# A change to a kernel

A Trainium2 kernel in raw Bass. Each change is traced through the code before it is run; then its result is given, and at the end why.

## The inputs

The reference program's inputs, by name, type and shape:

~~~text
x: float32 [1, 128, 256]
ctx_1024: float32 [1, 12544, 256]
L0_attn_w_attn: float32 [256, 768]
L0_attn_b_attn: float32 [768]
L0_attn_w_proj: float32 [256, 256]
L0_attn_b_proj: float32 [256]
L0_ffn_W: float32 [256, 256]
L0_ffn_b: float32 [256]
L0_ffn_V_r: float32 [256, 32]
L0_ffn_C: float32 [256, 32]
~~~

## The kernel

This version passes the check below. Lines that stand in the diff are not repeated here, as marked.

~~~python
from contextlib import ExitStack
import concourse.bass as bass
from concourse import mybir
F32 = mybir.dt.float32
F32R = mybir.dt.float32r
BF16 = mybir.dt.bfloat16
ALU = mybir.AluOpType
ACT = mybir.ActivationFunctionType
AX_X = mybir.AxisListType.X
P = 128
NHEAD = 16
EPS = 1e-5
MASKED = -1e30
STEP = 4
SLOTS = 8
RING = STEP * SLOTS
LAG = 3
SPLITS = 5
PROBS = 4
ENDING = 2
def perceiver_kernel(nc, x, ctx_rows, ctx_cols, w_qk, b_qk, w_v, b_v, w_proj, b_proj,
                     w_ffn, b_ffn, v_r, c_t, out):
    T, D = x.shape
    DC = D // P
    TILES = ctx_rows.shape[1] // D
    STEPS = -(-TILES // STEP)
    HD = D // NHEAD
    GROUPS = 4
# ... lines 29 to 36 stand in the diff
        return min(STEP, TILES - s * STEP)
    with ExitStack() as ctx:
        def sb(name, shape, dt=F32):
            return ctx.enter_context(nc.sbuf_tensor(name, shape, dt))
        def psum(name, shape):
            return ctx.enter_context(nc.psum_tensor(name, shape, F32))
        def sem(name):
# ... lines 44 to 50 stand in the diff
        normed = sb("normed", [P, D])
        normed_t = sb("normed_t", [P, DC, P])
        query_t = sb("query_t", [P, DC, P])
        bn = sb("bn", [P, 9])
        mean_var = sb("mean_var", [P, 2])
        minus_half = sb("minus_half", [P, 1])
        rstd = sb("rstd", [P, 1])
        rows_ring = sb("rows_ring", [P, RING, D])
        cols_ring = sb("cols_ring", [P, RING, DC, P])
        neg_max = sb("neg_max", [P, 2, STEP])
        sums = sb("sums", [P, 2, STEP])
        inv_sums = sb("inv_sums", [P, 2, STEP])
        probs = sb("probs", [P, PROBS, 2, STEP, P], F32R)
        rows_split = sb("rows_split", [P, SPLITS, STEP, 2, D], F32R)
        ident = sb("ident", [P, P])
        ident_bf = sb("ident_bf", [P, P], BF16)
# ... lines 67 to 72 stand in the diff
        bqk_sb = sb("bqk_sb", [P, 2 * DC])
        wv_sb = sb("wv_sb", [P, DC, D])
        bv_sb = sb("bv_sb", [1, D])
        wproj_sb = sb("wproj_sb", [P, DC, D])
# ... lines 77 to 110 stand in the diff
        stats_ready = sem("stats_ready")
        rstd_ready = sem("rstd_ready")
        normed_ready = sem("normed_ready")
        turned = sem("turned")
        turn_copied = sem("turn_copied")
        turn_copied_first = sem("turn_copied_first")
        scores_ready = sem("scores_ready")
        max_ready = sem("max_ready")
        exps_ready = sem("exps_ready")
        inverted = sem("inverted")
        probs_high = sem("probs_high")
        probs_ready = sem("probs_ready")
        rows_high = sem("rows_high")
        rows_ready = sem("rows_ready")
        summed = sem("summed")
        x1_ready = sem("x1_ready")
        x1_bias_ready = sem("x1_bias_ready")
        x2_ready = sem("x2_ready")
        x2_bias_ready = sem("x2_bias_ready")
        q_ready = sem("q_ready")
        k_ready = sem("k_ready")
        v_ready = sem("v_ready")
        q_copied = sem("q_copied")
        k_copied = sem("k_copied")
        parity_ready = sem("parity_ready")
        v_copied = sem("v_copied")
        head_scores_ready = sem("head_scores_ready")
        head_max_ready = sem("head_max_ready")
        shifted_ready = sem("shifted_ready")
        head_exp_ready = sem("head_exp_ready")
# ... lines 141 to 161 stand in the diff
            sp.dma_start(x0[:], x).then_inc(x_landed, 16)
            def load_cols(s):
                slot, n = s % SLOTS, tiles_of(s)
                if s >= SLOTS:
                    sp.wait_ge(scores_ready, s - SLOTS + 1)
                sp.dma_start(cols_ring[:, slot * STEP:slot * STEP + n].rearrange("p t c e -> p (t c e)"),
                             ctx_cols[:, s * STEP * D:(s * STEP + n) * D]).then_inc(cols_landed[slot], 16)
            def load_rows(s):
                slot, n = s % SLOTS, tiles_of(s)
                if s >= SLOTS:
                    sp.wait_ge(rows_ready, s - SLOTS + 1)
                sp.dma_start(rows_ring[:, slot * STEP:slot * STEP + n].rearrange("p t d -> p (t d)"),
                             ctx_rows[:, s * STEP * D:(s * STEP + n) * D]).then_inc(rows_landed[slot], 16)
            load_cols(0)
            load_cols(1)
            load_rows(0)
            for s in range(2, STEPS):
                load_cols(s)
                load_rows(s - 1)
            load_rows(STEPS - 1)
            for dst, src in weights:
                sp.dma_start(dst[:], src).then_inc(weights_landed, 16)
            sp.wait_ge(x3_ready, 1)
            sp.dma_start(out, x3[:]).then_inc(out_stored, 16)
            sp.wait_ge(out_stored, 16)
        @block.gpsimd
        def _(pool):
            pool.memset(ident[:], 0.0).then_inc(pool_step, 1)
            pool.memset(ident_bf[:], 0.0).then_inc(pool_step, 1)
            pool.memset(mask[:], 0.0).then_inc(pool_step, 1)
# ... lines 192 to 198 stand in the diff
            pool.affine_select(out=ident_bf[:], in_=ident_bf[:], compare_op=ALU.not_equal, fill=1.0, base=0,
                               pattern=[[-1, P]], channel_multiplier=1).then_inc(consts_ready, 1)
            pool.affine_select(out=mask[:], in_=mask[:], compare_op=ALU.is_ge, fill=MASKED, base=0,
                               pattern=[[-1, P]], channel_multiplier=1).then_inc(consts_ready, 1)
            pool.affine_select(out=in_head[:], in_=in_head[:], compare_op=ALU.is_ge, fill=0.0, base=0,
                               pattern=[[-HD, P // HD]], channel_multiplier=1).then_inc(pool_step, 1)
            pool.wait_ge(pool_step, 5)
            pool.affine_select(out=in_head[:], in_=in_head[:], compare_op=ALU.is_ge, fill=0.0, base=HD - 1,
                               pattern=[[HD, P // HD]], channel_multiplier=-1).then_inc(consts_ready, 1)
            pool.wait_ge(consts_ready, NCONSTS)
            def inverse_std(n):
# ... lines 210 to 225 stand in the diff
                for c in range(DC):
                    pe.wait_ge(normed_ready, DC * n + c + 1)
                    pe.transpose(turn[c][:, 0:P], normed[:, c * P:(c + 1) * P], ident[:]).then_inc(turned, 1)
            def score(s):
                n, slot = tiles_of(s), s % SLOTS
                into = scores[s % len(scores)]
                pe.wait_ge(cols_landed[slot], 16 * (s // SLOTS + 1))
                if s >= len(scores):
                    pe.wait_ge(probs_ready, s - len(scores) + 1)
                for t in range(n):
                    for c in range(DC):
                        last = pe.matmul(into[:, t * P:(t + 1) * P], cols_ring[:, slot * STEP + t, c, :],
                                         query_t[:, c, :], start=(c == 0), stop=(c == DC - 1))
                last.then_inc(scores_ready, 1)
            def weigh(s):
                n, b, pb = tiles_of(s), s % SPLITS, s % PROBS
                pe.wait_ge(rows_ready, s + 1)
                pe.wait_ge(probs_ready, s + 1)
                for t in range(n):
                    if s < STEPS - ENDING:
                        pe.matmul(weighted[:], probs[:, pb, 0, t, :],
                                  rows_split[:, b, t].rearrange("p i d -> p (i d)"),
                                  start=(s == 0 and t == 0), stop=False, skip_group_check=True)
                        last = pe.matmul(weighted[:, 0:D], probs[:, pb, 1, t, :], rows_split[:, b, t, 0, :],
                                         start=False, stop=(s == STEPS - ENDING - 1 and t == n - 1),
                                         skip_group_check=True)
                    else:
                        for i in range(2):
                            pe.matmul(weighted_end[:, 0:D], probs[:, pb, 0, t, :], rows_split[:, b, t, i, :],
                                      start=(s == STEPS - ENDING and t == 0 and i == 0), stop=False,
                                      skip_group_check=True)
                        last = pe.matmul(weighted_end[:, 0:D], probs[:, pb, 1, t, :], rows_split[:, b, t, 0, :],
                                         start=False, stop=(s == STEPS - 1 and t == n - 1), skip_group_check=True)
                last.then_inc(summed, 1)
            def keep_warm(count, into=turn[0][:]):
                for _ in range(count):
                    pe.matmul(into, warm[:, 0:P], warm[:, 0:into.shape[-1]], start=True, stop=True)
            def mask_scores(j):
                pe.matmul(head_scores[j][:], ident_bf[:], mask[:].unsqueeze(1).to_broadcast([P, HM, P]),
                          start=True, stop=False, skip_group_check=True)
            pe.wait_ge(warm_ready, 1)
            keep_warm(WARM_START)
            pe.wait_ge(consts_ready, NCONSTS)
            mask_scores(2)
            mask_scores(3)
            keep_warm(WARM_X)
            turn_normed(0)
            pe.wait_ge(turn_copied, 1)
            pe.wait_ge(turn_copied_first, 1)
            for s in range(STEPS + LAG):
                if s < STEPS:
                    score(s)
                if s >= LAG:
# ... lines 279 to 292 stand in the diff
                last.then_inc(q_ready if n < DC else k_ready, 1)
            def values(c):
# ... lines 295 to 353 stand in the diff
                act.wait_ge(turned, DC * n + 1)
                act.copy(dst[:, 0, :], turn[0][:, 0:P]).then_inc(turn_copied_first, 1)
            def split_rows(s):
                n, slot, b = tiles_of(s), s % SLOTS, s % SPLITS
                act.wait_ge(rows_landed[slot], 16 * (s // SLOTS + 1))
                if s >= SPLITS:
                    act.wait_ge(summed, s - SPLITS + 1)
                act.copy(rows_split[:, b, 0:n, 0, :], rows_ring[:, slot * STEP:slot * STEP + n, :])\
                   .then_inc(rows_high, 1)
            def exponents(s):
                n, b, on = tiles_of(s), s % 2, scores[s % len(scores)]
                act.wait_ge(max_ready, s + 1)
                if s >= 2:
                    act.wait_ge(inverted, s - 1)
                for t in range(n):
                    last = act.activation(on[:, t * P:(t + 1) * P], on[:, t * P:(t + 1) * P], ACT.Exp,
                                          bias=neg_max[:, b, t:t + 1], accum_out=sums[:, b, t:t + 1])
                last.then_inc(exps_ready, 1)
            copy_turn(0, query_t)
# ... lines 373 to 408 stand in the diff
            def link(ins):
# ... lines 410 to 429 stand in the diff
            dve.memset(warm[:], 0.0).then_inc(warm_ready, 1)
            dve.memset(bn[:, 6:8], 0.0).then_inc(eps_ready, 1)
# ... lines 432 to 438 stand in the diff
                dve.wait_ge(exps_ready, s + 1)
                dve.reciprocal(inv_sums[:, b, 0:n], sums[:, b, 0:n]).then_inc(inverted, 1)
            def maximum(s):
                n, b = tiles_of(s), s % 2
                dve.wait_ge(scores_ready, s + 1)
                if s >= 2:
                    dve.wait_ge(exps_ready, s - 1)
                dve.tensor_reduce(neg_max[:, b, 0:n],
                                  scores[s % len(scores)][:, 0:n * P].rearrange("p (t q) -> p t q", q=P),
                                  AX_X, ALU.max, negate=True).then_inc(max_ready, 1)
            def normalize(s):
                n, b, pb, on = tiles_of(s), s % 2, s % PROBS, scores[s % len(scores)]
                if s >= PROBS:
                    dve.wait_ge(summed, s - PROBS + 1)
                dve.wait_ge(inverted, s + 1)
                dve.tensor_tensor(probs[:, pb, 0, 0:n, :], on[:, 0:n * P].rearrange("p (t q) -> p t q", q=P),
                                  inv_sums[:, b, 0:n].unsqueeze(2).to_broadcast([P, n, P]),
                                  ALU.mult).then_inc(probs_high, 1)
                dve.wait_ge(probs_high, s + 1)
                for t in range(n):
                    last = dve.scalar_tensor_tensor(probs[:, pb, 1, t, :], on[:, t * P:(t + 1) * P],
                                                    inv_sums[:, b, t:t + 1], probs[:, pb, 0, t, :].bitcast(F32),
                                                    ALU.mult, ALU.subtract)
                last.then_inc(probs_ready, 1)
            for s in range(STEPS + 1):
                if s >= 1:
                    invert(s - 1)
                if s < STEPS:
                    maximum(s)
                if s >= 1:
                    normalize(s - 1)
            dve.wait_ge(consts_ready, NCONSTS)
            dve.tensor_reduce(parity[:], in_head[:].rearrange("p (h e) -> p e h", e=2), AX_X, ALU.add)\
               .then_inc(parity_ready, 1)
            dve.wait_ge(weights_landed, 16 * len(weights))
            dve.wait_ge(summed, STEPS - ENDING)
            link(dve.tensor_tensor(x0[:], weighted[:, D:2 * D], x0[:], ALU.add))
            link(dve.tensor_tensor(x0[:], weighted[:, 0:D], x0[:], ALU.add))
# ... lines 477 to 492 stand in the diff
                   .then_inc(exp_t_copied[j], 1)
# ... lines 494 to 527 stand in the diff
            dve.scalar_tensor_tensor(x3[:], ffn_ps[:, 0:D], rstd[:, 0:1], x2_bias[:], ALU.mult, ALU.add)\
               .then_inc(x3_ready, 1)
def kernel(**inputs):
    import numpy as np
    import concourse.bacc as bacc
    from concourse import mybir as mb
    from concourse.bass_utils import run_bass_kernel_spmd
    x = np.asarray(inputs["x"])[0]
    context = np.asarray(inputs["ctx_1024"])[0]
    w_attn = np.asarray(inputs["L0_attn_w_attn"])
    b_attn = np.asarray(inputs["L0_attn_b_attn"])
    D = x.shape[1]
# ... lines 540 to 545 stand in the diff
        "ctx_rows": tiles.transpose(1, 0, 2, 3).reshape(P, TILES * D),
# ... lines 547 to 559 stand in the diff
    nc = bacc.Bacc("TRN2", target_bir_lowering=False, num_devices=1)
    args = [nc.dram_tensor(name, a.shape, mb.dt.from_np(a.dtype), kind="ExternalInput").ap()
            for name, a in arrays.items()]
    out = nc.dram_tensor("out_dram", x.shape, mb.dt.from_np(x.dtype), kind="ExternalOutput").ap()
    perceiver_kernel(nc, *args, out)
    result = run_bass_kernel_spmd(nc, [arrays], core_ids=[0])
    return result.results[0]["out_dram"][None]
~~~

## The check

Each version is built for the chip and then run in the instruction-level simulator with its race detector on. The run must end, and the outputs must be finite and agree with the reference within bounds. A version can fail by a data race, a semaphore race, a deadlock, NaN or inf, wrong values, a read of memory that it has not written, or a refusal by the build. The simulator fills memory that was never written with NaN and refuses most reads of bytes that still belong to an earlier tile. The race detector takes semaphore waits and drains, with what follows from them, as order. Queue order serves between TensorE's matmuls and transposes, except in the row-tile case below; on another engine it does not order a compute instruction's write after an earlier compute instruction's read, whatever the distance. It also counts as data races, when nothing orders them, two engines on one PSUM bank and 32-partition quadrant, reads included; two matmuls from different row tiles of one tiling mode into one bank and quadrant; and two Pool instructions in which different Q7 cores both read or both write the same 16 partitions, the cores being counted from each operand's start partition. A wait on an engine's compute instruction covers its earlier compute instructions. Most reads of SBUF or PSUM bytes last written under another tensor's name are refused, padding included.

## Change 1, to the kernel above

~~~diff
--- before.py
+++ after.py
@@ -29,8 +29,7 @@
     HM = NHEAD // GROUPS
     def head_of(j, m):
         return (m // 2) * (NHEAD // DC) + 2 * j + m % 2
-    R = v_r.shape[-1]
-    HA = HD + 1
+    R = v_r.shape[0]
     SCALE = float(HD) ** -0.5
     assert T == P
     def tiles_of(s):
@@ -44,7 +43,6 @@
             return ctx.enter_context(nc.semaphore(name))
         x0 = sb("x0", [P, D])
         x1 = sb("x1", [P, D])
-        x2 = sb("x2", [P, D])
         x1_bias = sb("x1_bias", [P, D])
         x2_bias = sb("x2_bias", [P, D])
         x3 = sb("x3", [P, D])
@@ -67,6 +65,7 @@
         mask = sb("mask", [P, P], BF16)
         warm = sb("warm", [P, 512], BF16)
         ones = sb("ones", [1, P])
+        ones_pad = sb("ones_pad", [P, 2, 32])
         in_head = sb("in_head", [P, P // HD])
         parity = sb("parity", [P, 2])
         wqk_sb = sb("wqk_sb", [P, DC, 2 * DC, P])
@@ -77,34 +76,44 @@
         bproj_sb = sb("bproj_sb", [P, D])
         wffn_sb = sb("wffn_sb", [P, DC, D])
         bffn_sb = sb("bffn_sb", [P, D])
-        vr_sb = sb("vr_sb", [P, DC, R])
+        vr_sb = sb("vr_sb", [R, DC, P])
         ct_sb = sb("ct_sb", [R, D])
         q_t = sb("q_t", [P, DC, P])
         k_t = sb("k_t", [P, DC, 2, P])
-        v_ones = sb("v_ones", [P, NHEAD, HA])
+        bq_scaled = sb("bq_scaled", [P, DC])
+        v_pad = sb("v_pad", [P, DC, 2, HM, 32])
         head_max = sb("head_max", [P, GROUPS, HM])
         shifted = sb("shifted", [P, GROUPS, HM, P])
         head_exp = sb("head_exp", [P, GROUPS, HM, P])
         head_exp_t = sb("head_exp_t", [P, GROUPS, HM, P])
-        head_inv = sb("head_inv", [P, NHEAD])
-        y = sb("y", [P, NHEAD, HD])
+        inv_t = sb("inv_t", [P, DC, P])
         y_t = sb("y_t", [P, DC, P])
-        low_t = sb("low_t", [R, P])
+        proj_sums = sb("proj_sums", [P, DC])
+        proj_means = sb("proj_means", [P, DC])
+        wproj_centred = sb("wproj_centred", [P, DC, D])
+        x1_bias_sum = sb("x1_bias_sum", [P, 1])
+        x1_bias_mean = sb("x1_bias_mean", [P, 1])
+        x1_bias_centred = sb("x1_bias_centred", [P, D])
+        spent = sb("spent", [P, D])
+        x2_centred_t = sb("x2_centred_t", [P, DC, P])
         bank = [psum(f"bank{i}", [P, 512]) for i in range(8)]
         scores = [bank[0], bank[1], bank[6], bank[7], bank[5]]
         weighted, weighted_end = bank[2], bank[6]
         turn = [bank[5], bank[7]]
         head_scores = [bank[0], bank[1], bank[3], bank[4]]
-        q_ps, k_ps, v_ps = [bank[7], bank[1]], [bank[6], bank[5]], bank[2]
+        q_ps, k_ps, v_ps = [bank[6], bank[5]], [bank[5], bank[7]], bank[2]
+        low_rank_ps = bank[6]
         exp_t_ps = [bank[7], bank[6], bank[5], bank[0]]
-        y_ps = bank[2]
-        proj_ps, low_ps, ffn_ps = bank[3], bank[0], bank[4]
+        y_t_ps = [bank[2], bank[1]]
+        x2_ps, x2_t_ps, ffn_ps = bank[3], [bank[6], bank[7]], bank[4]
         x_landed = sem("x_landed")
         warm_ready = sem("warm_ready")
         rows_landed = [sem(f"rows_landed{i}") for i in range(SLOTS)]
         cols_landed = [sem(f"cols_landed{i}") for i in range(SLOTS)]
         weights_landed = sem("weights_landed")
         consts_ready = sem("consts_ready")
+        pads_ready = sem("pads_ready")
+        bq_scaled_ready = sem("bq_scaled_ready")
         pool_step = sem("pool_step")
         dve_step = sem("dve_step")
         eps_ready = sem("eps_ready")
@@ -141,21 +150,22 @@
         exp_turned = sem("exp_turned")
         exp_t_copied = [sem(f"exp_t_copied{j}") for j in range(GROUPS)]
         y_summed = sem("y_summed")
-        y_ready = sem("y_ready")
-        y_turned = sem("y_turned")
-        y_t_copied = sem("y_t_copied")
-        y_t_copied_first = sem("y_t_copied_first")
-        proj_ready = sem("proj_ready")
-        low_ready = sem("low_ready")
-        low_copied = sem("low_copied")
+        y_t_ready = sem("y_t_ready")
+        low_rank_ready = sem("low_rank_ready")
+        wffn_ready = sem("wffn_ready")
+        act_step = sem("act_step")
+        x1_bias_centred_ready = sem("x1_bias_centred_ready")
+        wproj_centred_ready = sem("wproj_centred_ready")
+        x2_t_ready = sem("x2_t_ready")
+        x2_t_copied = sem("x2_t_copied")
         ffn_ready = sem("ffn_ready")
         x3_ready = sem("x3_ready")
         out_stored = sem("out_stored")
         weights = [(wqk_sb, w_qk), (bqk_sb, b_qk), (wv_sb, w_v), (bv_sb, b_v),
                    (wproj_sb, w_proj), (bproj_sb, b_proj.to_broadcast([P, D])), (wffn_sb, w_ffn), (bffn_sb, b_ffn.to_broadcast([P, D])),
                    (vr_sb, v_r), (ct_sb, c_t)]
-        NCONSTS = 7
-        WARM_START, WARM_X, WARM_NORM1, WARM_HEADS, WARM_Y, WARM_NORM2 = 4, 2, 10, 2, 1, 4
+        NCONSTS = 6
+        WARM_START, WARM_X, WARM_NORM1, WARM_TURNS = 4, 2, 1, (2, 3, 0, 0)
         block = ctx.enter_context(nc.Block())
         @block.sync
         def _(sp):
@@ -192,7 +202,6 @@
             pool.memset(in_head[:], 1.0).then_inc(pool_step, 1)
             pool.memset(minus_half[:], -0.5).then_inc(consts_ready, 1)
             pool.memset(ones[:], 1.0).then_inc(consts_ready, 1)
-            pool.memset(v_ones[:], 1.0).then_inc(consts_ready, 1)
             pool.wait_ge(pool_step, 4)
             pool.affine_select(out=ident[:], in_=ident[:], compare_op=ALU.not_equal, fill=1.0, base=0,
                                pattern=[[-1, P]], channel_multiplier=1).then_inc(consts_ready, 1)
@@ -210,16 +219,20 @@
                 pool.wait_ge(stats_ready, n + 1)
                 pool.tensor_tensor(rstd[:], mean_var[:, 1:2], minus_half[:], ALU.pow).then_inc(rstd_ready, 1)
             inverse_std(0)
+            pool.memset(v_pad[:], 0.0).then_inc(pads_ready, 1)
+            pool.memset(ones_pad[:, 0, 0:HD], 1.0).then_inc(pads_ready, 1)
+            pool.memset(ones_pad[:, 0, HD:], 0.0).then_inc(pads_ready, 1)
+            pool.memset(ones_pad[:, 1, 0:HD], 0.0).then_inc(pads_ready, 1)
+            pool.memset(ones_pad[:, 1, HD:], 1.0).then_inc(pads_ready, 1)
             for s in range(STEPS):
                 n, slot, b = tiles_of(s), s % SLOTS, s % SPLITS
                 pool.wait_ge(rows_high, s + 1)
                 pool.tensor_tensor(rows_split[:, b, 0:n, 1, :], rows_ring[:, slot * STEP:slot * STEP + n, :],
                                    rows_split[:, b, 0:n, 0, :].bitcast(F32), ALU.subtract).then_inc(rows_ready, 1)
+            pool.wait_ge(weights_landed, 16 * len(weights))
+            pool.tensor_scalar(bq_scaled[:], bqk_sb[:, 0:DC], SCALE, None, ALU.mult).then_inc(bq_scaled_ready, 1)
             inverse_std(1)
             inverse_std(2)
-            pool.wait_ge(x2_ready, 1)
-            pool.wait_ge(weights_landed, 16 * len(weights))
-            pool.tensor_tensor(x2_bias[:], x2[:], bffn_sb[:], ALU.add).then_inc(x2_bias_ready, 1)
         @block.tensor
         def _(pe):
             def turn_normed(n):
@@ -279,14 +292,23 @@
                     weigh(s - LAG)
             pe.wait_ge(probs_ready, STEPS)
             mask_scores(0)
+            mask_scores(1)
             pe.wait_ge(weights_landed, 16 * len(weights))
             pe.wait_ge(x1_ready, 1)
+            for c in range(DC):
+                last = pe.matmul(low_rank_ps[:, c * D:(c + 1) * D], vr_sb[:, c, :], ct_sb[:], start=(c == 0),
+                                 stop=(c == DC - 1), skip_group_check=True)
+            last.then_inc(low_rank_ready, 1)
             pe.matmul(v_ps[:, 0:D], ones[:], bv_sb[:], start=True, stop=False, skip_group_check=True)
             keep_warm(WARM_NORM1)
             turn_normed(1)
             pe.wait_ge(turn_copied, 2)
             pe.wait_ge(turn_copied_first, 2)
             for n in [*range(DC, 2 * DC), *range(DC)]:
+                if n == 0:
+                    pe.wait_ge(wffn_ready, DC)
+                elif n == 1:
+                    pe.wait_ge(k_copied, 1)
                 ps = q_ps[n][:, 0:P] if n < DC else k_ps[n - DC][:, 0:P]
                 for c in range(DC):
                     last = pe.matmul(ps, wqk_sb[:, c, n, :], normed_t[:, c, :], start=(c == 0), stop=(c == DC - 1))
@@ -295,59 +317,68 @@
                 return pe.matmul(v_ps[:, 0:D], normed_t[:, c, :], wv_sb[:, c, :], start=False,
                                  stop=(c == DC - 1), skip_group_check=True)
             values(0)
-            pe.wait_ge(k_copied, 1)
-            pe.wait_ge(q_copied, 1)
+            pe.wait_ge(k_copied, DC)
+            pe.wait_ge(q_copied, DC)
             for j in range(GROUPS):
                 rows = slice(32 * j, 32 * j + 32)
                 for m in range(HM):
                     last = pe.matmul(head_scores[j][:, m * P:(m + 1) * P], q_t[rows, m // 2, :],
                                      k_t[rows, m // 2, m % 2, :], start=False, stop=True, skip_group_check=True)
                 last.then_inc(head_scores_ready, 1)
-                if j == 0:
-                    mask_scores(1)
-                elif j == 1:
+                if j == 1:
                     values(1).then_inc(v_ready, 1)
-            def weigh_values(j):
-                pe.wait_ge(exp_t_copied[j], 1)
-                for m in range(HM):
-                    h = head_of(j, m)
-                    last = pe.matmul(y_ps[:, h * HA:(h + 1) * HA], head_exp_t[:, j, m, :], v_ones[:, h, :],
-                                     start=True, stop=True, skip_group_check=True)
-                last.then_inc(y_summed, 1)
-            for j in range(GROUPS):
+            def turn_exps(j):
                 pe.wait_ge(head_exp_ready, j + 1)
                 for m in range(HM):
                     last = pe.transpose(exp_t_ps[j][:, m * P:(m + 1) * P], head_exp[:, j, m, :], ident[:])
                 last.then_inc(exp_turned, 1)
-                keep_warm(WARM_HEADS, y_ps[:, NHEAD * HA:])
-                if j >= 1:
-                    weigh_values(j - 1)
-                    if j < GROUPS - 1:
-                        keep_warm(WARM_HEADS, y_ps[:, NHEAD * HA:])
-            weigh_values(GROUPS - 1)
-            keep_warm(WARM_Y)
-            for c in range(DC):
-                pe.wait_ge(y_ready, c + 1)
-                pe.transpose(turn[c][:, 0:P], y[:].rearrange("p h d -> p (h d)")[:, c * P:(c + 1) * P], ident[:])\
-                  .then_inc(y_turned, 1)
-            pe.wait_ge(y_t_copied_first, 1)
-            pe.wait_ge(y_t_copied, 1)
-            for c in range(DC):
-                last = pe.matmul(proj_ps[:, 0:D], y_t[:, c, :], wproj_sb[:, c, :], start=(c == 0),
+            def weigh_values(j):
+                c, e = j // 2, j % 2
+                pe.wait_ge(exp_t_copied[j], 1)
+                for m in range(HM):
+                    pe.matmul(y_t_ps[c][32 * m:32 * m + 32, 0:P], v_pad[:, c, e, m, :], head_exp_t[:, j, m, :],
+                              start=(e == 0), stop=False, skip_group_check=True)
+                for m in range(HM):
+                    last = pe.matmul(y_t_ps[c][32 * m:32 * m + 32, P:2 * P], ones_pad[:, e, :],
+                                     head_exp_t[:, j, m, :], start=False, stop=(e == 1), skip_group_check=True)
+                last.then_inc(y_summed, 1)
+            turn_exps(0)
+            keep_warm(WARM_TURNS[0])
+            turn_exps(1)
+            keep_warm(WARM_TURNS[1])
+            turn_exps(2)
+            pe.wait_ge(v_copied, 2)
+            pe.wait_ge(pads_ready, 5)
+            weigh_values(0)
+            turn_exps(3)
+            weigh_values(1)
+            pe.wait_ge(x1_bias_centred_ready, 1)
+            pe.wait_ge(wproj_centred_ready, 1)
+            for c in range(DC):
+                pe.matmul(x2_t_ps[c][:, 0:P], x1_bias_centred[:, c * P:(c + 1) * P], ident[:], start=True,
+                          stop=False, skip_group_check=True)
+            pe.matmul(x2_ps[:, 0:D], ident[:], x1_bias[:], start=True, stop=False, skip_group_check=True)
+            weigh_values(2)
+            weigh_values(3)
+            def project_turned(c, i):
+                return pe.matmul(x2_t_ps[c][:, 0:P], wproj_centred[:, i, c * P:(c + 1) * P], y_t[:, i, :],
+                                 start=False, stop=(i == DC - 1), skip_group_check=True)
+            def project(i):
+                return pe.matmul(x2_ps[:, 0:D], y_t[:, i, :], wproj_sb[:, i, :], start=False,
+                                 stop=(i == DC - 1), skip_group_check=True)
+            pe.wait_ge(y_t_ready, 1)
+            project_turned(0, 0)
+            project(0)
+            project_turned(1, 0)
+            pe.wait_ge(y_t_ready, 2)
+            project_turned(0, 1).then_inc(x2_t_ready, 1)
+            project(1).then_inc(x2_ready, 1)
+            project_turned(1, 1).then_inc(x2_t_ready, 1)
+            for c in range(DC):
+                pe.wait_ge(x2_t_copied, c + 1)
+                last = pe.matmul(ffn_ps[:, 0:D], x2_centred_t[:, c, :], wffn_sb[:, c, :], start=(c == 0),
                                  stop=(c == DC - 1))
-            last.then_inc(proj_ready, 1)
-            keep_warm(WARM_NORM2)
-            turn_normed(2)
-            pe.wait_ge(turn_copied, 3)
-            pe.wait_ge(turn_copied_first, 3)
-            for c in range(DC):
-                last = pe.matmul(low_ps[0:R, 0:P], vr_sb[:, c, :], normed_t[:, c, :], start=(c == 0),
-                                 stop=(c == DC - 1))
-            last.then_inc(low_ready, 1)
-            for c in range(DC):
-                pe.matmul(ffn_ps[:, 0:D], normed_t[:, c, :], wffn_sb[:, c, :], start=(c == 0), stop=False)
-            pe.wait_ge(low_copied, 1)
-            pe.matmul(ffn_ps[:, 0:D], low_t[:], ct_sb[:], start=False, stop=True).then_inc(ffn_ready, 1)
+            last.then_inc(ffn_ready, 1)
         @block.scalar
         def _(act):
             def copy_turn(n, dst):
@@ -373,36 +404,57 @@
             for s in range(STEPS):
                 split_rows(s)
                 exponents(s)
+            act.wait_ge(weights_landed, 16 * len(weights))
+            act_links = [0]
+            def act_link(ins):
+                act_links[0] += 1
+                ins.then_inc(act_step, 1)
+                act.wait_ge(act_step, act_links[0])
+            for c in range(DC):
+                act_link(act.activation(spent[:], wproj_sb[:, c, :], ACT.Identity, accum_out=proj_sums[:, c:c + 1]))
+            act_link(act.mul(proj_means[:], proj_sums[:], -1.0 / D))
+            for c in range(DC):
+                last = act.activation(wproj_centred[:, c, :], wproj_sb[:, c, :], ACT.Identity,
+                                      bias=proj_means[:, c:c + 1])
+            last.then_inc(wproj_centred_ready, 1)
             copy_turn(1, normed_t)
-            act.wait_ge(weights_landed, 16 * len(weights))
+            act.wait_ge(x1_bias_ready, 1)
+            act_link(act.activation(spent[:], x1_bias[:], ACT.Identity, accum_out=x1_bias_sum[:]))
+            act_link(act.mul(x1_bias_mean[:], x1_bias_sum[:], -1.0 / D))
+            act.activation(x1_bias_centred[:], x1_bias[:], ACT.Identity, bias=x1_bias_mean[:])\
+               .then_inc(x1_bias_centred_ready, 1)
+            act.wait_ge(bq_scaled_ready, 1)
             for c in range(DC):
                 act.wait_ge(q_ready, c + 1)
-                last = act.activation(q_t[:, c, :], q_ps[c][:, 0:P], ACT.Identity, bias=bqk_sb[:, c:c + 1])
-            last.then_inc(q_copied, 1)
-            act.wait_ge(v_ready, 1)
-            act.copy(v_ones[:, :, 0:HD], v_ps[:, 0:D].rearrange("p (h d) -> p h d", h=NHEAD)).then_inc(v_copied, 1)
+                act.activation(q_t[:, c, :], q_ps[c][:, 0:P], ACT.Identity, bias=bq_scaled[:, c:c + 1], scale=SCALE)\
+                   .then_inc(q_copied, 1)
+            def exps_by_head(j):
+                act.wait_ge(head_max_ready, j + 1)
+                for m in range(HM):
+                    last = act.activation(head_exp[:, j, m, :], head_scores[j][:, m * P:(m + 1) * P], ACT.Exp,
+                                          bias=head_max[:, j, m:m + 1])
+                last.then_inc(head_exp_ready, 1)
+            def exps_shifted(j):
+                act.wait_ge(shifted_ready, j - 1)
+                act.activation(head_exp[:, j], shifted[:, j], ACT.Exp).then_inc(head_exp_ready, 1)
             def copy_exp_t(j):
                 act.wait_ge(exp_turned, j + 1)
                 act.copy(head_exp_t[:, j].rearrange("p m q -> p (m q)"), exp_t_ps[j][:])\
                    .then_inc(exp_t_copied[j], 1)
-            for j in range(GROUPS):
-                if j % 2 == 0:
-                    act.wait_ge(head_max_ready, j // 2 + 1)
-                    for m in range(HM):
-                        last = act.activation(head_exp[:, j, m, :], head_scores[j][:, m * P:(m + 1) * P], ACT.Exp,
-                                              bias=head_max[:, j, m:m + 1], scale=SCALE)
-                    last.then_inc(head_exp_ready, 1)
-                else:
-                    act.wait_ge(shifted_ready, j // 2 + 1)
-                    act.activation(head_exp[:, j], shifted[:, j], ACT.Exp, scale=SCALE).then_inc(head_exp_ready, 1)
-                if j == 2:
-                    copy_exp_t(1)
+            exps_by_head(0)
+            exps_by_head(1)
+            act.wait_ge(v_ready, 1)
+            act.wait_ge(pads_ready, 5)
+            v_view = v_ps[:, 0:D].rearrange("p (c e m d) -> p c e m d", c=DC, e=2, d=HD)
+            for e in range(2):
+                act.copy(v_pad[:, :, e, :, e * HD:(e + 1) * HD], v_view[:, :, e]).then_inc(v_copied, 1)
+            exps_shifted(2)
+            exps_shifted(3)
+            copy_exp_t(2)
             copy_exp_t(3)
-            act.wait_ge(y_turned, 1)
-            act.copy(y_t[:, 0, :], turn[0][:, 0:P]).then_inc(y_t_copied_first, 1)
-            copy_turn(2, normed_t)
-            act.wait_ge(low_ready, 1)
-            act.copy(low_t[:], low_ps[0:R, 0:P]).then_inc(low_copied, 1)
+            for c in range(DC):
+                act.wait_ge(x2_t_ready, c + 1)
+                act.copy(x2_centred_t[:, c, :], x2_t_ps[c][:, 0:P]).then_inc(x2_t_copied, 1)
         @block.vector
         def _(dve):
             link_count = [0]
@@ -410,20 +462,23 @@
                 link_count[0] += 1
                 ins.then_inc(dve_step, 1)
                 dve.wait_ge(dve_step, link_count[0])
+            def add_low_rank(c):
+                dve.wait_ge(low_rank_ready, 1)
+                dve.tensor_tensor(wffn_sb[:, c, :], low_rank_ps[:, c * D:(c + 1) * D], wffn_sb[:, c, :], ALU.add)\
+                   .then_inc(wffn_ready, 1)
             def layer_norm(n, src):
-                link(dve.bn_stats(bn[:, 0:6], src[:]))
+                link(dve.bn_stats(bn[:, 0:6], src))
                 dve.bn_aggr(mean_var[:], bn[:]).then_inc(stats_ready, 1)
                 dve.wait_ge(stats_ready, n + 1)
-                if n < 2:
-                    dve.wait_ge(rstd_ready, n + 1)
+                if n == 2:
+                    return
+                if n == 1:
+                    add_low_rank(0)
+                dve.wait_ge(rstd_ready, n + 1)
                 for c in range(DC):
                     half = slice(c * P, (c + 1) * P)
-                    if n < 2:
-                        dve.tensor_scalar(normed[:, half], src[:, half], mean_var[:, 0:1], rstd[:, 0:1],
-                                          ALU.subtract, ALU.mult).then_inc(normed_ready, 1)
-                    else:
-                        dve.tensor_scalar(normed[:, half], src[:, half], mean_var[:, 0:1], None, ALU.subtract)\
-                           .then_inc(normed_ready, 1)
+                    dve.tensor_scalar(normed[:, half], src[:, half], mean_var[:, 0:1], rstd[:, 0:1],
+                                      ALU.subtract, ALU.mult).then_inc(normed_ready, 1)
             def copy_turn(n, dst):
                 dve.wait_ge(turned, DC * n + 2)
                 dve.tensor_copy(dst[:, 1, :], turn[1][:, 0:P]).then_inc(turn_copied, 1)
@@ -432,7 +487,7 @@
             dve.memset(bn[:, 8:9], EPS * D).then_inc(eps_ready, 1)
             dve.wait_ge(eps_ready, 2)
             dve.wait_ge(x_landed, 16)
-            layer_norm(0, x0)
+            layer_norm(0, x0[:])
             copy_turn(0, query_t)
             def invert(s):
                 n, b = tiles_of(s), s % 2
@@ -477,16 +532,17 @@
             dve.wait_ge(summed, STEPS)
             dve.tensor_tensor(x1[:], weighted_end[:, 0:D], x0[:], ALU.add).then_inc(x1_ready, 1)
             dve.wait_ge(x1_ready, 1)
-            layer_norm(1, x1)
+            layer_norm(1, x1[:])
             dve.tensor_tensor(x1_bias[:], x1[:], bproj_sb[:], ALU.add).then_inc(x1_bias_ready, 1)
             copy_turn(1, normed_t)
+            add_low_rank(1)
             dve.wait_ge(parity_ready, 1)
             for c in range(DC):
                 dve.wait_ge(k_ready, c + 1)
                 for e in range(2):
                     last = dve.tensor_scalar(k_t[:, c, e, :], k_ps[c][:, 0:P], bqk_sb[:, DC + c:DC + c + 1],
                                              parity[:, e:e + 1], ALU.add, ALU.mult)
-            last.then_inc(k_copied, 1)
+                last.then_inc(k_copied, 1)
             def copy_exp_t(j):
                 dve.wait_ge(exp_turned, j + 1)
                 dve.tensor_copy(head_exp_t[:, j].rearrange("p m q -> p (m q)"), exp_t_ps[j][:])\
@@ -494,34 +550,22 @@
             for j in range(GROUPS):
                 dve.wait_ge(head_scores_ready, j + 1)
                 s_view = head_scores[j][:].rearrange("p (m k) -> p m k", k=P)
-                if j % 2 == 0:
-                    link(dve.tensor_reduce(head_max[:, j, :], s_view, AX_X, ALU.max, negate=True))
-                    dve.tensor_scalar(head_max[:, j, :], head_max[:, j, :], SCALE, None, ALU.mult)\
-                       .then_inc(head_max_ready, 1)
+                if j < 2:
+                    dve.tensor_reduce(head_max[:, j, :], s_view, AX_X, ALU.max, negate=True).then_inc(head_max_ready, 1)
                 else:
                     link(dve.tensor_reduce(head_max[:, j, :], s_view, AX_X, ALU.max))
                     dve.tensor_tensor(shifted[:, j], s_view,
                                       head_max[:, j, :].unsqueeze(2).to_broadcast([P, HM, P]),
                                       ALU.subtract).then_inc(shifted_ready, 1)
-                    if j == 1:
-                        copy_exp_t(0)
-            copy_exp_t(2)
-            dve.wait_ge(y_summed, GROUPS)
-            y_view = y_ps[:, 0:NHEAD * HA].rearrange("p (h a) -> p h a", a=HA)
-            link(dve.reciprocal(head_inv[:], y_view[:, :, HD]))
-            for c in range(DC):
-                half = slice(c * (NHEAD // DC), (c + 1) * (NHEAD // DC))
-                dve.tensor_tensor(y[:, half], y_view[:, half, 0:HD],
-                                  head_inv[:, half].unsqueeze(2).to_broadcast([P, NHEAD // DC, HD]),
-                                  ALU.mult).then_inc(y_ready, 1)
-            dve.wait_ge(y_turned, 2)
-            dve.tensor_copy(y_t[:, 1, :], turn[1][:, 0:P]).then_inc(y_t_copied, 1)
-            dve.wait_ge(proj_ready, 1)
-            dve.wait_ge(x1_bias_ready, 1)
-            dve.tensor_tensor(x2[:], proj_ps[:, 0:D], x1_bias[:], ALU.add).then_inc(x2_ready, 1)
+            copy_exp_t(0)
+            copy_exp_t(1)
+            for c in range(DC):
+                dve.wait_ge(y_summed, 2 * c + 2)
+                link(dve.reciprocal(inv_t[:, c, :], y_t_ps[c][:, P:2 * P]))
+                dve.tensor_tensor(y_t[:, c, :], y_t_ps[c][:, 0:P], inv_t[:, c, :], ALU.mult).then_inc(y_t_ready, 1)
             dve.wait_ge(x2_ready, 1)
-            layer_norm(2, x2)
-            copy_turn(2, normed_t)
+            layer_norm(2, x2_ps[:, 0:D])
+            dve.tensor_tensor(x2_bias[:], x2_ps[:, 0:D], bffn_sb[:], ALU.add).then_inc(x2_bias_ready, 1)
             dve.wait_ge(ffn_ready, 1)
             dve.wait_ge(x2_bias_ready, 1)
             dve.wait_ge(rstd_ready, 3)
@@ -540,6 +584,9 @@
     DC, TILES = D // P, context.shape[0] // P
     def chunked(w):
         return np.ascontiguousarray(w.reshape(-1, P, w.shape[-1]).transpose(1, 0, 2))
+    dims = np.arange(D).reshape(DC, 2 * DC, 2, D // NHEAD)
+    by_group = dims.transpose(1, 0, 2, 3).reshape(D)
+    by_pair = dims.reshape(DC, DC, 2, 2, D // NHEAD).transpose(1, 0, 3, 2, 4).reshape(D)
     tiles = context.reshape(TILES, P, DC, P)
     arrays = {
         "x": x,
@@ -547,13 +594,13 @@
         "ctx_cols": tiles.transpose(3, 0, 2, 1).reshape(P, TILES * D),
         "w_qk": chunked(w_attn[:, 0:2 * D]).reshape(P, DC, 2 * DC, P),
         "b_qk": b_attn[0:2 * D].reshape(2 * DC, P).T,
-        "w_v": chunked(w_attn[:, 2 * D:]),
-        "b_v": b_attn[None, 2 * D:],
-        "w_proj": chunked(np.asarray(inputs["L0_attn_w_proj"])),
+        "w_v": chunked(w_attn[:, 2 * D:][:, by_group]),
+        "b_v": b_attn[None, 2 * D:][:, by_group],
+        "w_proj": chunked(np.asarray(inputs["L0_attn_w_proj"])[by_pair]),
         "b_proj": np.asarray(inputs["L0_attn_b_proj"])[None],
         "w_ffn": chunked(np.asarray(inputs["L0_ffn_W"]).T),
         "b_ffn": np.asarray(inputs["L0_ffn_b"])[None],
-        "v_r": chunked(np.asarray(inputs["L0_ffn_V_r"])),
+        "v_r": np.asarray(inputs["L0_ffn_V_r"]).T.reshape(-1, DC, P),
         "c_t": np.asarray(inputs["L0_ffn_C"]).T,
     }
     arrays = {f"{name}_dram": np.ascontiguousarray(a) for name, a in arrays.items()}
~~~

### Trace

1. Hunks in order.
 - R is now `v_r.shape[0]`, and HA and `x2` go.
 - New SBUF: `ones_pad`, `bq_scaled`, `v_pad`, `inv_t`, `proj_sums`, `proj_means`, `wproj_centred`, `x1_bias_*`, `spent`, `x2_centred_t`. `vr_sb` is reshaped.
 - Banks: q=[6,5], k=[5,7], low rank=6, y_t=[2,1], x2=3, x2_t=[6,7], ffn=4.
 - Semaphores are renamed, and NCONSTS goes 7 to 6.
 - Pool loses the `v_ones` memset and the x2 bias, and gains five pad memsets and `bq_scaled`.
 - PE: `mask_scores(1)` moves early; low-rank product, projection-layer and turned-output rewrites.
 - ACT centres weights and bias and copies `v_pad`. DVE adds the low-rank term into `wffn_sb` and normalizes in transposed layout.
 - Host: `by_group`, `by_pair`, and `v_r` transposed.

2. Constants. `consts_ready` is raised by `minus_half`, `ones`, `ident`, `ident_bf`, `mask` and the second `in_head` select, which makes 6 and matches NCONSTS. `pool_step` still reaches 4, then 5. With 16 heads, two D chunks (the reshapes to (DC, 2·DC, 2, HD) fit D=256), HD=16, HM=4. The space growth is roughly ten KiB per partition over large rings that sum far below the limit.

3. Low rank in bank 6. Does it overwrite live `weighted_end`? PE waits `x1_ready` 1, raised by the DVE instruction that reads it, so no. c=0 has start=True and clears the bank's bits; c=1 writes columns 256..511 with clear bits and overwrites. Operands are `vr_sb[:, c, :]` [R,P] and `ct_sb` [R,D], giving [P,D], the shape of `wffn_sb[:, c, :]`. DVE adds half 0 inside `layer_norm(1)` and half 1 after `copy_turn(1)`. q in bank 6 waits `wffn_ready` 2, so both reads are done. No cycle: PE issues the low-rank product before it needs `normed_ready`, and K needs only the turn copies.

4. q/k banks. K n=2 goes to bank 5 and n=3 to bank 7, after `turn_copied` 2 and `turn_copied_first` 2. q n=1 goes to bank 5: is K chunk 0 read? `k_copied` now rises per c, and PE waits for 1. DVE may then be reading bank 7 while PE writes 6 and 5, and ACT bank 6 while PE writes 5. These are distinct banks. PE waits `k_copied` 2 and `q_copied` 2 before the head scores.

5. Masks. `mask_scores(1)` writes bank 1 after `probs_ready` STEPS, when scores are dead. Does a later start clear its bits before the head scores? Writes between go to 6, 2, 5 and 7 only. Closed.

6. Scaling. `q_t = SCALE*q + SCALE*b`, with `bq_scaled` written by Pool after `weights_landed` and ACT waiting `bq_scaled_ready`. Exponents drop SCALE, and `head_max` with negate serves as bias for j=0,1. For j=2,3 `shifted_ready` is awaited at j-1 = 1 and 2, which matches two increments.

7. ACT statistics. Both writes of `spent` are separated by `act_link`; the third follows further links. `proj_sums` is linked before `mul`, and `proj_means` linked before use as bias. `act_step` runs 1,2,3 then 4,5, each wait at its own count. `x1_bias` is read after `x1_bias_ready`. The mean over D of each weight row and of the bias is removed, which equals centring x2.

8. `v_pad`. Who writes the zero halves? Pool `memset(v_pad)` counts in `pads_ready`; ACT waits 5 before the two copies and PE waits `v_copied` 2 and `pads_ready` 5. `ones_pad` is fully written by the four memsets. The pad memsets all start at partition 0, so each core keeps its own 16 partitions.

9. Layout. `by_group` orders (j, a, b, d), position 64j+16m+d with m=2a+b; `v_view` with j=2c+e reads that. Output row is 32m+16e+d of chunk c, for head 8(m//2)+4c+2e+m%2. `by_pair` transposes (a,c,e,b,d) to (c,a,b,e,d), position 128c+32m+16e+d. These agree.

10. Bits in banks 2 and 1. Four matmuls for j=0 use start=True on quadrants 0..3, columns 0:P. The Trainium skill's PSUM page confines the clearing to the quadrants written, so m=3 does not reset m=0. The sum matmuls have start=False onto clear bits at P:2P and overwrite; j=1 accumulates both. K is 128 throughout, so these are column tiles of one full row span. The output starts 0/32/64/96 are the column positions that the Trainium skill's TensorE page allows.

11. Bank reuse in the head stage.
 - Bank 2: v was read by ACT, covered by `v_copied` 2.
 - Bank 7 (exp_t 0): K chunk 1 is copied.
 - Bank 6 (exp_t 1): q is copied.
 - Bank 5: `keep_warm` before `turn_exps(2)` meets no reader.
 - Bank 0 (exp_t 3): `head_exp_ready` 4 covers ACT's first exponents, and those followed DVE's reduce.
 - Bank 1 (y_t 1): `exp_t_copied[2]` covers ACT's exponents of j=1; `exp_t_copied[0]` covers DVE's reduce.
 - x2_t in 6 and 7: `exp_t_copied[1]` and `[0]` were awaited in `weigh_values(1)` and `(0)`.
 - x2 in bank 3 and ffn in 4: `head_exp_ready` 4 implies `shifted_ready` 2, hence DVE is done.

12. Is there a cycle there? ACT runs exponents 0,1, waits `v_ready` (PE raises it after j=1 scores), then exponents 2,3, then copies 2,3. PE's `turn_exps(2)` needs `head_exp_ready` 3; `weigh_values(0)` needs DVE's copy 0, which needs `exp_turned` 1. `turn_exps(3)` precedes the need for copy 3. DVE needs `head_scores_ready` 4, given before any turn. All advance.

13. Tail. `y_t_ready` 1 comes after `y_summed` 2, while PE fills bank 1; DVE reads bank 2. The reciprocal is linked before its use, and only one multiply input is in PSUM. `project_turned(0,1)` raises `x2_t_ready` 1 and ACT reads bank 6 while PE writes 3 and 7. `project(1)` raises `x2_ready`; DVE reads bank 3 while PE writes ffn in 4. `x1_bias` reaches PE through ACT's `x1_bias_centred_ready`.

14. Same-queue reuse. `mean_var` is rewritten by `bn_aggr` for n=2 after the n=1 normalization read it; is that ordered? Later `dve_step` waits cover the earlier read, and `rstd_ready` 2 covers Pool. Pool's third write of `rstd` waits `stats_ready` 3, a DVE increment later than the readers of `rstd`. The final x3 waits `ffn_ready`, `x2_bias_ready` and `rstd_ready` 3. It computes rstd·(x2 centred times combined weights) + x2 + bias, the old sum.

15. Weighing. No fault was met. The riskiest access is the column-tiled accumulation into banks 2 and 1 with per-quadrant starts, closed by `start=(e == 0)` per m and by `pe.wait_ge(v_copied, 2)`. The forecast is a pass, the residual doubt being the new partition-96 output tiles.

Verdict before the run: it passes the check (chance of passing: 85 in 100).

### Result

The version passed the check. It also gave the right result on a Trainium2 chip.

## Why change 1 passed

A near version failed with a data race:

~~~text
PsumBankConflict: PSUM bank conflict (core 0): DVE READ(bank6) and the earlier PE WRITE(bank6) both use PSUM bank 6, partitions 0-31, and nothing orders them: the earlier instruction is PE instruction #412 and engine DVE is only synchronized with PE instructions through #411.
Prior Instruction I-752 :  PE Matmult out=[dt.float32@bank6_set+256:[[512, 128], [1, 256]]] in=[dt.float32@ct_sb_set:[[256, 32], [1, 256]], dt.float32@vr_sb_set+128:[[256, 32], [1, 128]]] start_tensor_calc=False stop_tensor_calc=True tile_size=(32, 128) tile_position=(0, 0)  update:S[low_rank_ready]++1
[cut]
~~~

From that version to this one:

~~~diff
--- before.py
+++ after.py
@@ -297,6 +297,7 @@
             pe.wait_ge(x1_ready, 1)
             for c in range(DC):
-                pe.matmul(low_rank_ps[:, c * D:(c + 1) * D], vr_sb[:, c, :], ct_sb[:], start=(c == 0),
-                          stop=(c == DC - 1), skip_group_check=True).then_inc(low_rank_ready, 1)
+                last = pe.matmul(low_rank_ps[:, c * D:(c + 1) * D], vr_sb[:, c, :], ct_sb[:], start=(c == 0),
+                                 stop=(c == DC - 1), skip_group_check=True)
+            last.then_inc(low_rank_ready, 1)
             pe.matmul(v_ps[:, 0:D], ones[:], bv_sb[:], start=True, stop=False, skip_group_check=True)
             keep_warm(WARM_NORM1)
@@ -463,5 +464,5 @@
                 dve.wait_ge(dve_step, link_count[0])
             def add_low_rank(c):
-                dve.wait_ge(low_rank_ready, c + 1)
+                dve.wait_ge(low_rank_ready, 1)
                 dve.tensor_tensor(wffn_sb[:, c, :], low_rank_ps[:, c * D:(c + 1) * D], wffn_sb[:, c, :], ALU.add)\
                    .then_inc(wffn_ready, 1)
~~~

The riskiest place is bank 6, where both halves of the low-rank product share 512 columns. DVE reads half 0 in `add_low_rank(0)`, and PE's matmul for c=1 writes half 1, so the two must be ordered. The columns differ, but the bank and quadrants are the same.

This version raises the semaphore once, after the loop: `last.then_inc(low_rank_ready, 1)`. DVE's `dve.wait_ge(low_rank_ready, 1)` therefore covers both matmuls.

The near version attached `.then_inc(low_rank_ready, 1)` to each matmul and waited for `c + 1`. For c=0 that orders DVE only after the first. The message says this directly: DVE is synchronized through #411, and #412 writes `bank6_set+256`, the half at column 256. The rule comes from the check and the message; the Trainium skill's PSUM page also has different columns of one bank and quadrant colliding.

On the other side of the reads, `pe.wait_ge(wffn_ready, DC)` holds q's write into bank 6 until both DVE adds are done. `pe.wait_ge(x1_ready, 1)` keeps the low-rank write behind DVE's read of `weighted_end`.

The later overlaps use separate banks: DVE reads `y_t_ps[0]` in bank 2 while PE fills bank 1. The host permutations are exact rearrangements, and the projection's centring is equal in algebra though not in rounding, so values hold within the bounds. The chip result is its own run.

The trace in hindsight. The forecast was right. Steps 3 and 10 to 13 carry it, but step 3 checks bank 6 only before the product and after both adds. It never tests DVE's read of half 0 against the matmul for c=1, nor quotes `last.then_inc(low_rank_ready, 1)`, the line the near run shows to matter.

Step 2 is false: "roughly ten KiB per partition". With D=256 and R=32, additions are 9248 bytes, removals 3712, net 5536 bytes.

The pass settles the doubt over the "partition-96 output tiles".

To carry over. When a product is split by columns inside one PSUM bank, check that the reader of the first half waits for the product's last matmul into that bank and quadrant, not for the one that wrote its columns, unless PE itself waits for that read before its next matmul there.
